# A change to a kernel

A Trainium2 kernel in raw Bass. Each change is traced through the code before it is run; then its result is given, and at the end why.

## The inputs

The reference program's inputs, by name, type and shape:

~~~text
x: float32 [6250, 256]
src: int32 [200000]
dst: int32 [200000]
L0_gnn_Wk: float32 [256, 256]
L0_gnn_bk: float32 [256]
L0_gnn_Wq: float32 [256, 256]
L0_gnn_bq: float32 [256]
L0_gnn_Wv: float32 [256, 256]
L0_gnn_bv: float32 [256]
L0_gnn_Wa: float32 [256, 256]
L0_gnn_ba: float32 [256]
L0_gnn_rel_att: float32 [8, 32, 32]
L0_gnn_rel_msg: float32 [8, 32, 32]
L0_gnn_rel_pri: float32 [8]
L0_gnn_skip: float32 []
L0_mix_kln_weight: float32 [8, 1, 32]
L0_mix_kln_bias: float32 [8, 1, 32]
L0_mix_vln_weight: float32 [8, 1, 32]
L0_mix_vln_bias: float32 [8, 1, 32]
L0_ffn_Wg: float32 [256, 8]
L0_ffn_bg: float32 [8]
L0_ffn_W1: float32 [8, 256, 1024]
L0_ffn_b1: float32 [8, 1024]
L0_ffn_W2: float32 [8, 1024, 256]
L0_ffn_b2: float32 [8, 256]
~~~

## The kernel

This version passes the check below. Parts that the changes do not touch are left out, as marked.

~~~python
from contextlib import ExitStack
import concourse.bass as bass
from concourse import mybir
F32 = mybir.dt.float32
I32 = mybir.dt.int32
U32 = mybir.dt.uint32
ALU = mybir.AluOpType
ACT = mybir.ActivationFunctionType
X = mybir.AxisListType.X
P = 128
N = 6250
E = 200000
D = 256
H = 8
DK = D // H
HALVES = D // P
NT = 50
RT = -(-N // P)
NP = NT * P
SLOTS = 8
GROUPS = 8
FAST = SLOTS * GROUPS
UNROLL = 3
BLOCKS = 13
EROWS = BLOCKS * P
SCHED = 512
SKIP = 65536.0
PASSES = -(-RT * GROUPS // UNROLL)
NEG = -1.0e30
LN_EPS = 1e-5
NE = 8
HID = 1024
HC = HID // P
TOK = 2 * P
PJ = 9
ATT = 30
SPL = 12
FFN = 12
def bcast(ap, dims):
    return ap.to_broadcast(dims)
def build(nc, a, out):
    kvd = nc.dram_tensor("kv_table", (NP, 2 * D), F32, kind="Internal").ap()
    xntd = nc.dram_tensor("xn_transposed", (NT, P, D), F32, kind="Internal").ap()
    aggd = nc.dram_tensor("aggregated", (NT, P, D), F32, kind="Internal").ap()
    rpd = nc.dram_tensor("row_pointers", ((NT + 1) * P, 1), I32, kind="Internal").ap()
    schedd = nc.dram_tensor("schedule", (SCHED, 2), I32, kind="Internal").ap()
    with ExitStack() as root:
        root.enter_context(nc.allow_non_contiguous_dma(reason="columns of a few thousand entries, once"))
        def sb(ctx, name, shape, dt=F32):
            return ctx.enter_context(nc.sbuf_tensor(name, shape, dt))
        def pb(ctx, name, shape, dt=F32):
            return ctx.enter_context(nc.psum_tensor(name, shape, dt))
        def sem(name):
            return root.enter_context(nc.semaphore(name))
        ident = sb(root, "ident", [P, P])
        ones = sb(root, "ones", [P, P])
        a_fold = sb(root, "a_fold", [P, HALVES, D])
        mix_w = sb(root, "mix_w", [P, HALVES, P])
        aba = sb(root, "aba", [P, D])
        small = sb(root, "small", [P, 16])
        alpha = small[:, 0:1]
        two_minus_alpha = small[:, 1:2]
        eps_ln = small[:, 2:3]
        zero_col = small[:, 3:4]
        valid = sb(root, "valid", [P, NT])
        att = ExitStack()
        qtab = sb(att, "qtab", [P, NT, D])
        start_f = sb(att, "start_f", [P, NT])
        deg_f = sb(att, "deg_f", [P, NT])
        counts = sb(att, "counts", [1, 4], I32)
        over_n = sb(att, "over_n", [1, 2 * NT], I32)
        sched = sb(att, "sched", [1, 2 * SCHED], I32)
        idx_tab = sb(att, "idx_tab", [P, NT * FAST], I32)
        neg_tab = sb(att, "neg_tab", [P, NT * FAST])
        pro = ExitStack()
        wq = sb(pro, "wq", [P, HALVES, D])
        wkv = sb(pro, "wkv", [P, HALVES, 2 * D])
        bias = sb(pro, "bias", [P, 3 * D])
        kln_wc = sb(pro, "kln_wc", [P, HALVES])
        kln_bc = sb(pro, "kln_bc", [P, HALVES])
        vln_wb = sb(pro, "vln_wb", [P, D])
        vln_bb = sb(pro, "vln_bb", [P, D])
        head_mask = sb(pro, "head_mask", [P, P])
        pre = ExitStack()
        w_raw = sb(pre, "w_raw", [P, 4, HALVES, D])
        b_col = sb(pre, "b_col", [P, 4, HALVES])
        rel = sb(pre, "rel", [P, 2, HALVES, P])
        pri = sb(pre, "pri", [P, HALVES])
        qdiag = sb(pre, "qdiag", [P, HALVES, P])
        adiag = sb(pre, "adiag", [P, P])
        first = sb(pre, "first", [P, BLOCKS], I32)
        first_f = sb(pre, "first_f", [P, BLOCKS])
        spread = sb(pre, "spread", [P, EROWS])
        firsts = sb(pre, "firsts", [P, EROWS])
        junk = sb(pre, "junk", [P, EROWS])
        node_i = sb(pre, "node_i", [P, NT], I32)
        node_f = sb(pre, "node_f", [P, NT])
        coarse = sb(pre, "coarse", [P, NT])
        block_f = sb(pre, "block_f", [P, NT])
        block_i = sb(pre, "block_i", [P, NT], I32)
        rows = sb(pre, "rows", [P, NT, P], I32)
        fine = sb(pre, "fine", [P, NT])
        start_i = sb(pre, "start_i", [P, NT + 1], I32)
        end_i = sb(pre, "end_i", [P, NT], I32)
        end_f = sb(pre, "end_f", [P, NT])
        slot_i = sb(pre, "slot_i", [P, FAST], I32)
        slot_f = sb(pre, "slot_f", [P, FAST])
        fpos_i = sb(pre, "fpos_i", [P, SCHED // P], I32)
        fpos = sb(pre, "fpos", [P, SCHED // P])
        window = sb(pre, "window", [P, NT, FAST], I32)
        upto = sb(pre, "upto", [NT, NT])
        tmax = sb(pre, "tmax", [NT, 1])
        tint = sb(pre, "tint", [NT, 2], I32)
        tng = sb(pre, "tng", [NT, 4])
        gend = sb(pre, "gend", [P, NT])
        grow = sb(pre, "grow", [P, NT])
        orow = sb(pre, "orow", [P, 2 * NT])
        sch_f = sb(pre, "sch_f", [P, SCHED // P, 4])
        sch_i = sb(pre, "sch_i", [P, SCHED // P, 2], I32)
        k3_i = sb(pre, "k3_i", [1, SCHED], I32)
        k3_f = sb(pre, "k3_f", [1, SCHED])
        cnt_f = sb(pre, "cnt_f", [1, 4])
        pre_ps = ExitStack()
        ps_first = pb(pre_ps, "ps_first", [P, 4, 512])
        ps_w = pb(pre_ps, "ps_w", [P, 3, 512])
        ps_small = pb(pre_ps, "ps_small", [P, 512])
        pre_ps.close()
        pre.close()
        prj = ExitStack()
        xt = sb(prj, "xt", [P, 2, D])
        st6 = sb(prj, "st6", [P, 2, 6])
        mv = sb(prj, "mv", [P, 2, 2])
        rstd = sb(prj, "rstd", [P, 2, 1])
        xn = sb(prj, "xn", [P, 2, D])
        hsum = sb(prj, "hsum", [P, 2, H])
        hss = sb(prj, "hss", [P, 2, H])
        hr = sb(prj, "hr", [P, 2, H])
        xc = sb(prj, "xc", [P, 2, D])
        sq = sb(prj, "sq", [P, 2, D])
        nh = sb(prj, "nh", [P, 2, D])
        xnt = sb(prj, "xnt", [P, 2, HALVES, P])
        kvst = sb(prj, "kvst", [P, 2, 2 * D])
        zeros = sb(prj, "zeros", [P, 512])
        s_col = sb(prj, "s_col", [P, HALVES])
        t_col = sb(prj, "t_col", [P, HALVES])
        mtmp = sb(prj, "mtmp", [P, 4, P])
        prj_ps = ExitStack()
        ps_t = pb(prj_ps, "ps_t", [P, 2, 512])
        ps_q = pb(prj_ps, "ps_q", [P, 2, 512])
        ps_kv = pb(prj_ps, "ps_kv", [P, 2, 512])
        ps_g = pb(prj_ps, "ps_g", [P, 512])
        prj_ps.close()
        prj.close()
        pro.close()
        acc = sb(att, "acc", [P, NT, D])
        m_tab = sb(att, "m_tab", [P, NT, H])
        z_tab = sb(att, "z_tab", [P, NT, H])
        kv = [sb(att, f"kv{k}", [P, SLOTS, 2 * D]) for k in range(UNROLL)]
        idx = [sb(att, f"idx{k}", [P, SLOTS], I32) for k in range(UNROLL)]
        prod = sb(att, "prod", [P, SLOTS * D])
        ex = [sb(att, f"ex{k}", [P, (SLOTS + 1) * H]) for k in range(UNROLL)]
        hmax = [sb(att, f"hmax{k}", [P, H]) for k in range(UNROLL)]
        mnew = [sb(att, f"mnew{k}", [P, H]) for k in range(UNROLL)]
        zsum = [sb(att, f"zsum{k}", [P, H]) for k in range(UNROLL)]
        o_pos = sb(att, "o_pos", [P, 2])
        o_posi = sb(att, "o_posi", [P, 1], I32)
        o_win = sb(att, "o_win", [P, SLOTS], I32)
        o_msk = sb(att, "o_msk", [P, 2, SLOTS])
        iota8 = sb(att, "iota8", [P, SLOTS])
        att_ps = ExitStack()
        ps_sum = [pb(att_ps, f"ps_sum{k}", [P, 512]) for k in range(UNROLL)]
        att_ps.close()
        att.close()
        w1 = sb(root, "w1", [P, NE, HALVES, HID])
        w2 = sb(root, "w2", [P, NE, HC, D])
        wg = sb(root, "wg", [P, HALVES, NE])
        b1 = sb(root, "b1", [P, NE * HC])
        b1r = sb(root, "b1r", [NE * HC, P])
        b2 = sb(root, "b2", [NE, D])
        bgb = sb(root, "bgb", [P, NE])
        iotae = sb(root, "iotae", [P, NE])
        fx = sb(root, "fx", [P, 2, D])
        fxnt = sb(root, "fxnt", [P, 2, HALVES, P])
        fagg = sb(root, "fagg", [P, 2, D])
        faggt = sb(root, "faggt", [P, 2, HALVES, P])
        x2 = sb(root, "x2", [P, 2, D])
        x3 = sb(root, "x3", [P, 2, D])
        x3t = sb(root, "x3t", [P, HALVES, TOK])
        fst = sb(root, "fst", [P, 2, 6])
        fmv = sb(root, "fmv", [P, 2, 2])
        frs = sb(root, "frs", [P, 2, 1])
        lg = sb(root, "lg", [P, 2, NE])
        top = sb(root, "top", [P, 2, 8])
        topi = sb(root, "topi", [P, 2, 8], U32)
        topf = sb(root, "topf", [P, 2, 8])
        gw = sb(root, "gw", [P, 2, 4])
        wd = sb(root, "wd", [P, 2, NE])
        wd2 = sb(root, "wd2", [P, 2, NE])
        wdt = sb(root, "wdt", [NE, 2, P])
        hid = sb(root, "hid", [P, 2, HC, TOK])
        ffn_ps = ExitStack()
        ps_h = pb(ffn_ps, "ps_h", [P, 4, 2, TOK])
        ps_y = pb(ffn_ps, "ps_y", [P, 2, 2, D])
        ps_a = pb(ffn_ps, "ps_a", [P, 2, D])
        ps_b = pb(ffn_ps, "ps_b", [P, 512])
        names = """pool_const w_in small_in first_in dve_pre dve_prj dve_att dve_pjl dve_attl dve_spt dve_spl dve_ffl ffn_step dve_step act_pre pe_pre
            block_ready rows_in start_ready start_out end_in window_in sched_ready sched_out sched_in prep_done
            tables_ready pool_step pool_ready
            xnt_ready kvst_ready st_free xnt_out kv_out x2_free x_in0 x_in1 x_free var_ready std_ready xn_ready xt_ps hss_ready hstd_ready
            nh_ready proj_ps gram_ps x_loaded prj_stored gram_done mix_ready
            o_idx o_winin o_kvidx o_gath o_sready o_pready o_vready o_sum att_done agg_out agg_ready left
            w_ffn w_ffns fx_in fagg_in fxn_in agt_ps agt_sb res_ps var2 std2 x3_ready x3_ps x3_sb gate_ps gate_d gate_e gate_n wd_ready wdt_ps wdt_sb
            b2_ps h_ps h_sb y_ps y_used out_ready outd in_free b1_ps ffn_const""".split()
        S = {n: sem(n) for n in names}
        idx_ready = [sem(f"idx_ready{k}") for k in range(UNROLL)]
        kv_free = [sem(f"kv_free{k}") for k in range(UNROLL)]
        gathered = [sem(f"gathered{k}") for k in range(UNROLL)]
        s_ready = [sem(f"s_ready{k}") for k in range(UNROLL)]
        p_ready = [sem(f"p_ready{k}") for k in range(UNROLL)]
        v_ready = [sem(f"v_ready{k}") for k in range(UNROLL)]
        summed = [sem(f"summed{k}") for k in range(UNROLL)]
        def chain(eng, s, i=0, per=0, first=0):
            n = [0]
            def link(ins, carry=False):
                n[0] += 1
                ins.then_inc(s, 1)
                eng.wait_ge(s, i * per + first + n[0])
                if carry:
                    eng.sem_inc(S["dve_step"], 1)
            link.n = n
            return link
# ... lines 232 to 234 left out
        def gather(pool, dst_ap, table, idx_ap, bound, s):
            pool.indirect_dma_start(out=dst_ap, out_offset=None, in_=table,
                                    in_offset=bass.IndirectOffsetOnAxis(ap=idx_ap, axis=0),
                                    bounds_check=bound, oob_is_err=False).then_inc(s, 16)
        def pool_wait(pool, s, value):
            pool.wait_ge(s, value)
            pool.sem_inc(S["pool_step"], 1)
# ... lines 242 to 289 left out
            def load(i):
                sp.dma_start(fagg[:, :, :], aggd[bass.ds(2 * i, 2)].rearrange("t p f -> p t f")).then_inc(S["fx_in"], 16)
                sp.dma_start(fxnt[:, :, :, :], xntd[bass.ds(2 * i, 2)].rearrange("t p (c f) -> p t c f", c=HALVES))\
                    .then_inc(S["fx_in"], 16)
                sp.dma_start(fx[:, :, :], a["x"][bass.ds(2 * i * P, TOK), :].rearrange("(t p) f -> p t f", p=P))\
                    .then_inc(S["fx_in"], 16)
            def store(i):
                sp.wait_ge(S["out_ready"], i + 1)
                sp.dma_start(out[bass.ds(2 * i * P, TOK), :].rearrange("(t p) f -> p t f", p=P), x2[:, :, :])\
                    .then_inc(S["outd"], 16)
                sp.wait_ge(S["outd"], 16 * i + 16)
                sp.sem_inc(S["x2_free"], 1)
# ... lines 302 to 309 left out
        def _(pool):
# ... lines 311 to 352 left out
            for s in range(SLOTS):
                g.memset(iota8[:, s:s + 1], float(s)).then_inc(S["pool_ready"], 1)
            pool.wait_ge(S["tables_ready"], 1)
            passes = pool.value_load(counts[0:1, 0:1], min_val=1, max_val=PASSES)
# ... lines 357 to 491 left out
                def up(e):
                    for q in range(HC // 2):
                        pe.wait_ge(S["h_sb"], 32 * i + 4 * e + q + 1)
                        for j in range(2):
                            c0 = (2 * q + j) * P
                            for c in range(HALVES):
                                ins = mm(ps_h[:, q, j, :], w1[:, e, c, c0:c0 + P], x3t[:, c, :],
                                         start=(c == 0), stop=(c == HALVES - 1), skip_group_check=True)
                        ins.then_inc(S["h_ps"], 1)
                def down(e):
                    pe.wait_ge(S["h_sb"], 32 * i + 4 * (e + 1) + 4)
                    pe.wait_ge(S["y_used"], 8 * i + e + 1)
                    for b in range(2):
                        for c in range(HC):
                            ins = mm(ps_y[:, e % 2, b, :], hid[:, e % 2, c, b * P:(b + 1) * P], w2[:, e, c, :],
                                     start=(c == 0), stop=(c == HC - 1))
                    ins.then_inc(S["y_ps"], 1)
# ... lines 509 to 579 left out
        def _(dve):
# ... lines 581 to 600 left out
            ts(adiag[:, :], ident[:, :], alpha, None, ALU.mult).then_inc(S["dve_pre"], 1)
            dve.wait_ge(S["pe_pre"], 3)
            v.tensor_copy(wq[:, :, :], ps_w[:, 0, :].rearrange("p (c n) -> p c n", c=HALVES))
            v.tensor_copy(wkv[:, :, 0:D], ps_w[:, 1, :].rearrange("p (c n) -> p c n", c=HALVES))
            v.tensor_copy(wkv[:, :, D:2 * D], ps_w[:, 2, :].rearrange("p (c n) -> p c n", c=HALVES))
            v.tensor_copy(a_fold[:, :, :], ps_small[:, :].rearrange("p (c n) -> p c n", c=HALVES)).then_inc(S["dve_pre"], 1)
            dve.wait_ge(S["pe_pre"], 4)
            link(v.tensor_copy(bias[:, :].rearrange("p (a n) -> p a n", a=3), ps_w[:, :, 0:D]))
            for c in range(4):
                w = min(512, EROWS - 512 * c)
                ins = v.tensor_copy(firsts[:, 512 * c:512 * c + w], ps_first[:, c, 0:w])
            link(ins)
            link(v.tensor_copy(node_f[:, :], node_i[:, :]))
            with dve.Fori(0, NT) as t:
                ts(junk[:, :], firsts[:, :], node_f[:, bass.ds(t, 1)], 0.0, ALU.is_lt, ALU.add,
                   accum_out=coarse[:, bass.ds(t, 1)]).then_inc(S["dve_att"], 1)
                dve.wait_ge(S["dve_att"], t + 1)
            link(ts(block_f[:, :], coarse[:, :], -1.0, 0.0, ALU.add, ALU.max))
            v.tensor_copy(block_i[:, :], block_f[:, :]).then_inc(S["block_ready"], 1)
            dve.wait_ge(S["rows_in"], 16 * NT)
            with dve.Fori(0, NT) as t:
                ts(junk[:, 0:P], rows[:, bass.ds(t, 1), :].rearrange("p a c -> p (a c)"), node_f[:, bass.ds(t, 1)], 0.0,
                   ALU.is_lt, ALU.add, accum_out=fine[:, bass.ds(t, 1)]).then_inc(S["dve_att"], 1)
                dve.wait_ge(S["dve_att"], NT + t + 1)
            link(stt(start_f[:, :], block_f[:, :], float(P), fine[:, :], ALU.mult, ALU.add))
            v.tensor_copy(start_i[:, 0:NT], start_f[:, :]).then_inc(S["start_ready"], 1)
            dve.wait_ge(S["end_in"], 16)
            link(v.tensor_copy(end_f[:, :], end_i[:, :]))
            link(tt(deg_f[:, :], end_f[:, :], start_f[:, :], ALU.subtract))
            ts(valid[:, :], deg_f[:, :], 0.5, None, ALU.is_gt).then_inc(S["dve_pre"], 1)
            dve.wait_ge(S["pe_pre"], 5)
            link(red(tmax[:, :], ps_small[0:NT, 0:P], X, ALU.max))
            link(ts(tint[:, 0:1], tmax[:, :], float(SLOTS - 1), None, ALU.add))
            link(ts(tint[:, 1:2], tint[:, 0:1], 3, None, ALU.logical_shift_right))
            link(v.tensor_copy(tng[:, 2:3], tint[:, 1:2]))
            link(ts(tng[:, 0:1], tng[:, 2:3], 1.0, float(GROUPS), ALU.max, ALU.min))
            link(ts(tng[:, 3:4], tng[:, 2:3], -float(GROUPS), 0.0, ALU.add, ALU.max))
            ts(tng[:, 1:2], tng[:, 3:4], 1.0, None, ALU.max).then_inc(S["dve_pre"], 1)
            dve.wait_ge(S["pe_pre"], 6)
            v.tensor_copy(gend[:, :], ps_small[:, 128:128 + NT])
            v.tensor_copy(grow[:, :], ps_small[:, 192:192 + NT])
            v.tensor_copy(orow[:, 0:NT], ps_small[:, 256:256 + NT])
            link(v.tensor_copy(orow[:, NT:2 * NT], ps_small[:, 320:320 + NT]))
            v.tensor_copy(over_n[:, 0:NT], orow[0:1, NT:2 * NT])
            link(tt(over_n[:, NT:2 * NT], orow[0:1, 0:NT], orow[0:1, NT:2 * NT], ALU.subtract))
            link(v.tensor_copy(fpos[:, :], fpos_i[:, :]))
            for c in range(SCHED // P):
                link(ts(junk[:, 0:RT], gend[:, 0:RT], fpos[:, c:c + 1], 0.0, ALU.is_le, ALU.add,
                        accum_out=sch_f[:, c, 0:1]))
                link(stt(junk[:, 0:RT], gend[:, 0:RT], fpos[:, c:c + 1], grow[:, 0:RT], ALU.is_le, ALU.mult,
                         accum_out=sch_f[:, c, 1:2]))
                link(tt(sch_f[:, c, 2:3], fpos[:, c:c + 1], sch_f[:, c, 1:2], ALU.subtract))
            link(ts(sch_f[:, :, 2], sch_f[:, :, 2], float(GROUPS - 1), None, ALU.min))
            link(stt(sch_f[:, :, 3], sch_f[:, :, 0], float(GROUPS), sch_f[:, :, 2], ALU.mult, ALU.add))
            v.tensor_copy(sch_i[:, :, 0], sch_f[:, :, 0])
            v.tensor_copy(sch_i[:, :, 1], sch_f[:, :, 3]).then_inc(S["sched_ready"], 1)
            link(v.tensor_copy(k3_f[:, :], k3_i[:, :]))
            link(ts(junk[0:1, 0:SCHED], k3_f[:, :], gend[0:1, RT - 1:RT], 0.0, ALU.is_lt, ALU.add, accum_out=cnt_f[:, 0:1]))
            link(ts(cnt_f[:, 1:2], ps_small[0:1, 384:385], 0.5, None, ALU.is_gt))
            link(v.tensor_copy(counts[:, 0:2], cnt_f[:, 0:2]))
            link(v.tensor_copy(slot_f[:, :], slot_i[:, :]))
            neg3 = neg_tab[:, :].rearrange("p (t s) -> p t s", t=NT)
            link(tt(neg3, bcast(slot_f[:, :].unsqueeze(1), [P, NT, FAST]), bcast(deg_f[:, :].unsqueeze(2), [P, NT, FAST]),
                    ALU.is_ge))
            dve.wait_ge(S["window_in"], 16 * NT)
            link(stt(idx_tab[:, :], neg_tab[:, :], SKIP, window[:, :, :].rearrange("p t s -> p (t s)"), ALU.mult, ALU.add))
            link(ts(neg_tab[:, :], neg_tab[:, :], NEG, None, ALU.mult))
            dve.wait_ge(S["sched_in"], 16)
            link(v.memset(zeros[:, :], 0.0))
            dve.sem_inc(S["x_free"], 1)
            dve.sem_inc(S["prep_done"], 1)
            pairs = range(2)
            with dve.Fori(0, NT // 2) as i:
                pl = chain(dve, S["dve_pjl"], i, PJ)
                for b in pairs:
                    dve.wait_ge(S[f"x_in{b}"], 16 * i + 16)
                    ins = v.bn_stats(st6[:, b, :], xt[:, b, :])
                pl(ins, carry=True)
                for b in pairs:
                    v.bn_aggr(mv[:, b, :], st6[:, b, :]).then_inc(S["var_ready"], 1)
                for b in pairs:
                    dve.wait_ge(S["std_ready"], 2 * i + b + 1)
                    pl(v.reciprocal(rstd[:, b, :], rstd[:, b, :]))
                    dve.wait_ge(S["var_ready"], 2 * i + b + 1)
                    ts(xn[:, b, :], xt[:, b, :], mv[:, b, 0:1], rstd[:, b, :], ALU.subtract, ALU.mult)\
                        .then_inc(S["xn_ready"], 1)
                dve.wait_ge(S["xn_ready"], 2 * i + 2)
                dve.sem_inc(S["x_free"], 1)
                xn4 = xn[:, :, :].rearrange("p b (h d) -> p b h d", h=H)
                for b in pairs:
                    ins = red(hsum[:, b, :], xn4[:, b], X, ALU.add)
                pl(ins)
                pl(ts(hsum[:, :, :], hsum[:, :, :], 1.0 / DK, None, ALU.mult))
                for b in pairs:
                    ins = tt(xc[:, b, :].rearrange("p (h d) -> p h d", h=H), xn4[:, b],
                             bcast(hsum[:, b, :].unsqueeze(2), [P, H, DK]), ALU.subtract)
                pl(ins)
                pl(tt(sq[:, :, :], xc[:, :, :], xc[:, :, :], ALU.mult))
                for b in pairs:
                    red(hss[:, b, :], sq[:, b, :].rearrange("p (h d) -> p h d", h=H), X, ALU.add)\
                        .then_inc(S["hss_ready"], 1)
                dve.wait_ge(S["hstd_ready"], 2 * i + 2)
                pl(ts(hss[:, :, :], hss[:, :, :], LN_EPS, None, ALU.add))
                pl(v.reciprocal(hr[:, :, :], hss[:, :, :]))
                dve.wait_ge(S["gram_ps"], 2 * i + 1)
                for b in pairs:
                    tt(nh[:, b, :].rearrange("p (h d) -> p h d", h=H), xc[:, b, :].rearrange("p (h d) -> p h d", h=H),
                       bcast(hr[:, b, :].unsqueeze(2), [P, H, DK]), ALU.mult).then_inc(S["nh_ready"], 1)
                for b in pairs:
                    dve.wait_ge(S["proj_ps"], 2 * i + b + 1)
                    tt(qtab[:, bass.ds(2 * i + b, 1), :].rearrange("p a f -> p (a f)"), ps_q[:, b, 0:D], bias[:, 0:D], ALU.add)
                    dve.wait_ge(S["st_free"], i + 1)
                    tt(kvst[:, b, :], ps_kv[:, b, :], bias[:, D:3 * D], ALU.add).then_inc(S["kvst_ready"], 1)
                assert pl.n[0] == PJ, pl.n[0]
            dve.wait_ge(S["gram_ps"], NT + 1)
            for c in range(HALVES):
                cs = slice(c * P, (c + 1) * P)
                sums = ps_g[:, D + c * P:D + (c + 1) * P]
                link(stt(mtmp[:, 0, :], sums, 1.0, ident[:, :], ALU.mult, ALU.mult, accum_out=s_col[:, c:c + 1]))
                link(tt(t_col[:, c:c + 1], kln_wc[:, c:c + 1], s_col[:, c:c + 1], ALU.mult))
                link(tt(mtmp[:, 0, :], ps_g[:, cs], vln_wb[:, cs], ALU.mult))
                link(ts(mtmp[:, 0, :], mtmp[:, 0, :], kln_wc[:, c:c + 1], None, ALU.mult))
                link(stt(mtmp[:, 1, :], vln_bb[:, cs], t_col[:, c:c + 1], mtmp[:, 0, :], ALU.mult, ALU.add))
                link(tt(mtmp[:, 2, :], sums, vln_wb[:, cs], ALU.mult))
                link(stt(mtmp[:, 3, :], vln_bb[:, cs], float(N), mtmp[:, 2, :], ALU.mult, ALU.add))
                link(stt(mtmp[:, 0, :], mtmp[:, 3, :], kln_bc[:, c:c + 1], mtmp[:, 1, :], ALU.mult, ALU.add))
                link(stt(mtmp[:, 1, :], mtmp[:, 0, :], 1.0 / N, head_mask[:, :], ALU.mult, ALU.mult))
                link(stt(mix_w[:, c, :], ident[:, :], two_minus_alpha, mtmp[:, 1, :], ALU.mult, ALU.add))
            dve.wait_ge(S["st_free"], NT // 2 + 1)
            dve.sem_inc(S["mix_ready"], 1)
            v.memset(m_tab[:, :, :], NEG)
            v.memset(z_tab[:, :, :], 0.0)
            v.memset(o_win[:, :], 0)
            link(v.memset(acc[:, :, :], 0.0))
            dve.sem_inc(S["tables_ready"], 1)
            def column(tab, t, w):
                return tab[:, bass.ds(t, 1), :].rearrange("p a f -> p (a f)")
            def stage(k, w, first):
                v.tensor_copy(idx[k][:, :], idx_tab[:, bass.ds(w * SLOTS, SLOTS)]).then_inc(idx_ready[k], 1)
            def scores(ln, k, t, neg, done):
                e3 = ex[k][:, 0:SLOTS * H].rearrange("p (s h) -> p s h", s=SLOTS)
                m = column(m_tab, t, H)
                ln(tt(prod[:, :].rearrange("p (s f) -> p s f", s=SLOTS), kv[k][:, :, 0:D],
                      bcast(qtab[:, bass.ds(t, 1), :], [P, SLOTS, D]), ALU.mult))
                ln(red(ex[k][:, 0:SLOTS * H], prod[:, :].rearrange("p (a d) -> p a d", d=DK), X, ALU.add))
                ln(tt(e3, e3, bcast(neg.unsqueeze(2), [P, SLOTS, H]), ALU.add))
                ln(red(hmax[k][:, :], e3.rearrange("p s h -> p h s"), X, ALU.max))
                ln(tt(mnew[k][:, :], hmax[k][:, :], m, ALU.max))
                tt(ex[k][:, SLOTS * H:], m, mnew[k][:, :], ALU.subtract)
                ln(tt(e3, e3, bcast(mnew[k][:, :].unsqueeze(1), [P, SLOTS, H]), ALU.subtract))
                ts(m, mnew[k][:, :], 1.0, None, ALU.mult).then_inc(done, 1)
            def weigh(ln, k, t, ready, value, done):
                e3 = ex[k][:, 0:SLOTS * H].rearrange("p (s h) -> p s h", s=SLOTS)
                z = column(z_tab, t, H)
                v4 = kv[k][:, :, D:2 * D].rearrange("p s (h d) -> p s h d", h=H)
                dve.wait_ge(ready, value)
                tt(v4, v4, bcast(e3.unsqueeze(3), [P, SLOTS, H, DK]), ALU.mult).then_inc(done, 1)
                red(zsum[k][:, :], e3.rearrange("p s h -> p h s"), X, ALU.add)
                ln(tt(z, z, ex[k][:, SLOTS * H:], ALU.mult))
                ln(tt(z, z, zsum[k][:, :], ALU.add))
            def add_up(ln, k, t, ready, value):
                o = column(acc, t, D)
                o3 = o.rearrange("p (h d) -> p h d", h=H)
                ln(tt(o3, o3, bcast(ex[k][:, SLOTS * H:].unsqueeze(2), [P, H, DK]), ALU.mult))
                dve.wait_ge(ready, value)
                ln(tt(o, o, ps_sum[k][:, 0:D], ALU.add))
            def entry(f):
                t = dve.value_load(sched[0:1, bass.ds(2 * f, 1)], min_val=0, max_val=NT - 1)
                w = dve.value_load(sched[0:1, bass.ds(2 * f + 1, 1)], min_val=0, max_val=NT * GROUPS - 1)
                return t, w
            passes = dve.value_load(counts[0:1, 0:1], min_val=1, max_val=PASSES)
            for k in range(UNROLL):
                w = dve.value_load(sched[0:1, 2 * k + 1:2 * k + 2], min_val=0, max_val=NT * GROUPS - 1)
                stage(k, w, True)
            with dve.Fori(0, passes) as i:
                ln = chain(dve, S["dve_attl"], i, ATT)
                ent = [entry(i * UNROLL + k) for k in range(UNROLL)]
                nxt = [entry(i * UNROLL + UNROLL + k)[1] for k in range(UNROLL)]
                def front(k):
                    t, w = ent[k]
                    dve.wait_ge(gathered[k], 16 * SLOTS * i + 16 * SLOTS)
                    scores(ln, k, t, neg_tab[:, bass.ds(w * SLOTS, SLOTS)], s_ready[k])
                    stage(k, nxt[k], False)
                    dve.wait_ge(s_ready[k], i + 1)
                def back(k):
                    weigh(ln, k, ent[k][0], p_ready[k], i + 1, v_ready[k])
                def total(k):
                    add_up(ln, k, ent[k][0], summed[k], i + 1)
                front(0)
                front(1)
                back(0)
                front(2)
                back(1)
                total(0)
                back(2)
                total(1)
                total(2)
                assert ln.n[0] == ATT, ln.n[0]
            flag = dve.value_load(counts[0:1, 1:2], min_val=0, max_val=1)
            with dve.If(flag > 0):
                with dve.Fori(0, NT) as t:
                    n = dve.value_load(over_n[0:1, bass.ds(t, 1)], min_val=1, max_val=E // SLOTS + 1)
                    n0 = dve.value_load(over_n[0:1, bass.ds(t + NT, 1)], min_val=0, max_val=E // SLOTS + NT)
                    lt = chain(dve, S["dve_spt"], t, 2)
                    lt(ts(o_pos[:, 0:1], start_f[:, bass.ds(t, 1)], float(FAST), None, ALU.add))
                    lt(ts(o_pos[:, 1:2], deg_f[:, bass.ds(t, 1)], -float(FAST), None, ALU.add), carry=True)
                    with dve.Fori(0, n) as i:
                        ln = chain(dve, S["dve_spl"], n0 + i, SPL)
                        v.tensor_copy(o_posi[:, :], o_pos[:, 0:1]).then_inc(S["o_idx"], 1)
                        ln(ts(o_msk[:, 0, :], iota8[:, :], o_pos[:, 1:2], None, ALU.is_ge))
                        ts(o_msk[:, 1, :], o_msk[:, 0, :], NEG, None, ALU.mult)
                        dve.wait_ge(S["o_winin"], 16 * (n0 + i) + 16)
                        stt(idx[0][:, :], o_msk[:, 0, :], SKIP, o_win[:, :], ALU.mult, ALU.add).then_inc(S["o_kvidx"], 1)
                        ts(o_pos[:, 0:1], o_pos[:, 0:1], float(SLOTS), None, ALU.add)
                        ln(ts(o_pos[:, 1:2], o_pos[:, 1:2], -float(SLOTS), None, ALU.add))
                        dve.wait_ge(S["o_gath"], 16 * SLOTS * (n0 + i) + 16 * SLOTS)
                        scores(ln, 0, t, o_msk[:, 1, :], S["o_sready"])
                        weigh(ln, 0, t, S["o_pready"], n0 + i + 1, S["o_vready"])
                        add_up(ln, 0, t, S["o_sum"], n0 + i + 1)
                        assert ln.n[0] == SPL, ln.n[0]
            link(ts(z_tab[:, :, :], z_tab[:, :, :], 0.5, None, ALU.max))
            link(v.reciprocal(z_tab[:, :, :], z_tab[:, :, :]))
            link(tt(z_tab[:, :, :], z_tab[:, :, :], bcast(valid[:, :].unsqueeze(2), [P, NT, H]), ALU.mult))
            acc4 = acc[:, :, :].rearrange("p t (h d) -> p (t h) d", h=H)
            link(tt(acc4, acc4, bcast(z_tab[:, :, :].rearrange("p t h -> p (t h)").unsqueeze(2), [P, NT * H, DK]), ALU.mult))
            dve.sem_inc(S["att_done"], 1)
            dve.wait_ge(S["agg_ready"], 1)
            dve.wait_ge(S["ffn_const"], 2)
            dve.wait_ge(S["w_ffns"], 64)
            link(v.tensor_copy(iotae[:, :], topi[:, 0, :]))
            dve.sem_inc(S["y_used"], 2)
            dve.sem_inc(S["ffn_step"], 1)
            with dve.Fori(0, NT // 2) as i:
                ln = chain(dve, S["dve_ffl"], i, FFN)
                dve.wait_ge(S["res_ps"], i + 1)
                dve.wait_ge(S["fx_in"], 48 * i + 48)
                dve.wait_ge(S["x2_free"], i + 1)
                ln(tt(x2[:, :, :], ps_a[:, :, :], fx[:, :, :], ALU.add))
                dve.sem_inc(S["in_free"], 1)
                ln(tt(x2[:, :, :], x2[:, :, :], bcast(aba[:, :].unsqueeze(1), [P, 2, D]), ALU.add))
                for b in pairs:
                    ins = v.bn_stats(fst[:, b, :], x2[:, b, :])
                ln(ins, carry=True)
                v.bn_aggr(fmv[:, 0, :], fst[:, 0, :])
                v.bn_aggr(fmv[:, 1, :], fst[:, 1, :]).then_inc(S["var2"], 1)
                dve.wait_ge(S["std2"], i + 1)
                ln(v.reciprocal(frs[:, :, :], frs[:, :, :]))
                for b in pairs:
                    ins = ts(x3[:, b, :], x2[:, b, :], fmv[:, b, 0:1], frs[:, b, :], ALU.subtract, ALU.mult)
                ins.then_inc(S["x3_ready"], 1)
                dve.wait_ge(S["gate_ps"], i + 1)
                ln(tt(lg[:, :, :], ps_b[:, 64:64 + 2 * NE].rearrange("p (b e) -> p b e", b=2),
                      bcast(bgb[:, :].unsqueeze(1), [P, 2, NE]), ALU.add), carry=True)
                for b in pairs:
                    ins = v.max(top[:, b, :], lg[:, b, :])
                ln(ins, carry=True)
                for b in pairs:
                    v.max_index(topi[:, b, :], top[:, b, :], lg[:, b, :])
                tt(gw[:, :, 0:1], top[:, :, 1:2], top[:, :, 0:1], ALU.subtract).then_inc(S["gate_d"], 1)
                dve.wait_ge(S["gate_d"], i + 1)
                ln(v.tensor_copy(topf[:, :, :], topi[:, :, :]))
                dve.wait_ge(S["gate_e"], i + 1)
                ln(ts(gw[:, :, 2:3], gw[:, :, 1:2], 1.0, None, ALU.add))
                ln(v.reciprocal(gw[:, :, 3:4], gw[:, :, 2:3]))
                ln(tt(gw[:, :, 2:3], gw[:, :, 1:2], gw[:, :, 3:4], ALU.mult))
                for b in pairs:
                    ts(wd[:, b, :], iotae[:, :], topf[:, b, 0:1], gw[:, b, 3:4], ALU.is_equal, ALU.mult)
                    ins = ts(wd2[:, b, :], iotae[:, :], topf[:, b, 1:2], gw[:, b, 2:3], ALU.is_equal, ALU.mult)
                ln(ins)
                tt(wd[:, :, :], wd[:, :, :], wd2[:, :, :], ALU.add).then_inc(S["wd_ready"], 1)
                dve.wait_ge(S["wd_ready"], i + 1)
                for e in range(NE):
                    dve.wait_ge(S["y_ps"], 8 * i + e + 1)
                    for b in pairs:
                        ins = stt(x2[:, b, :], ps_y[:, e % 2, b, :], wd[:, b, e:e + 1], x2[:, b, :], ALU.mult, ALU.add)
                    ins.then_inc(S["y_used"], 1)
                    dve.wait_ge(S["y_used"], 8 * i + e + 3)
                dve.wait_ge(S["b2_ps"], i + 1)
                ln(tt(x2[:, :, :], x2[:, :, :], ps_a[:, :, :], ALU.add))
                dve.sem_inc(S["out_ready"], 1)
                dve.sem_inc(S["ffn_step"], 1)
                assert ln.n[0] == FFN, ln.n[0]
def kernel(**inputs):
    import numpy as np
    import concourse.bacc as bacc
    from concourse.bass_utils import run_bass_kernel_spmd as run
    nc = bacc.Bacc("TRN2", target_bir_lowering=False, num_devices=1)
    arrays = {k: np.ascontiguousarray(v) for k, v in inputs.items()}
    arrays["x"] = np.concatenate([arrays["x"], np.zeros((NP - N, D), arrays["x"].dtype)])
    arrays["src"] = np.concatenate([arrays["src"], np.zeros(FAST, arrays["src"].dtype)]).reshape(-1, 1)
    arrays["dst"] = np.concatenate([arrays["dst"], np.full(EROWS * P - E, 1 << 20, arrays["dst"].dtype)]).reshape(EROWS, P)
    for k in arrays:
        if "ln_" in k:
            arrays[k] = arrays[k].reshape(-1)
    arrays["L0_gnn_skip"] = arrays["L0_gnn_skip"].reshape(1)
    dram = {k: nc.dram_tensor(k, v.shape, mybir.dt.from_np(v.dtype), kind="ExternalInput").ap() for k, v in arrays.items()}
    out = nc.dram_tensor("out", (NP, D), F32, kind="ExternalOutput").ap()
    build(nc, dram, out)
    r = run(nc, [arrays], core_ids=[0])
    return r.results[0]["out"][:N]
~~~

## The check

Each version is built for the chip and then run in the instruction-level simulator with its race detector on. The run must end, and the outputs must be finite and agree with the reference within bounds. A version can fail by a data race, a semaphore race, a deadlock, NaN or inf, wrong values, a read of memory that it has not written, or a refusal by the build. The simulator fills memory that was never written with NaN and refuses most reads of bytes that still belong to an earlier tile.

## Change 1, to the kernel above

~~~diff
--- before.py
+++ after.py
@@ -18,7 +18,7 @@
 RT = -(-N // P)
 NP = NT * P
 SLOTS = 8
-GROUPS = 8
+GROUPS = 2
 FAST = SLOTS * GROUPS
 UNROLL = 3
 BLOCKS = 13
~~~

### Trace

1. One hunk: `GROUPS = 8` becomes 2. `FAST` falls from 64 to 16. `PASSES` falls from ceil(49*8/3)=131 to ceil(98/3)=33. Touched: `idx_tab`, `neg_tab`, `slot_i`, `slot_f`, `window`, the padding of `src`, the clamps on `tng` and `sch_f`, the `value_load` bounds, the start `o_pos`, and every address allocated after `idx_tab` in `att`.

2. Is the schedule still in range? `tng[:, 0:1]` is clamped to 1..2, so 49 tiles give at most 98 entries. `counts[0]` counts k3 values below `gend[RT-1]`; if k3 steps by `UNROLL`, as `PASSES` implies, that is 33, equal to `max_val`. The last pass i=32 reads entries 96..98, and the look-ahead reads 99..101, below `SCHED`=512. Entry 98 lies past the total: t=49, remainder capped at `GROUPS - 1`=1, w=49*2+1=99, exactly `NT * GROUPS - 1`. The slice is [792, 800) of an 800-wide table. In range.

3. Does a middle entry name the right slots? Tile 20 with two groups everywhere: f=40 gives t=20, cumulative 40, remainder 0, w=40, columns 320..327. `idx_tab` is laid out as t*16+s, and 20*16=320. f=41 gives 328..335. Both factors come from the same constant.

4. The mean degree is 200000/6250=32, so most nodes now exceed 16. Are edges 16 and up dropped? `tng[:, 3:4]` becomes max(ng-2, 0). For a tile whose largest degree is 47, ng=(47+7)>>3=6 and the overflow is 4. The flag comes from `ps_small[0:1, 384:385]`; its matmul is left out, but `> 0.5` fits a sum of overflows. `with dve.If(flag > 0)` is then taken. It starts at `start_f + FAST` with remainder `deg_f - FAST`, and each trip moves both by 8. Degree 47: remainders 31, 23, 15, 7; the last trip keeps iota 0..6. All 47 edges are counted once.

5. Do the overflow counters agree across tiles? `over_n[NT:]` is the inclusive sum minus the own count, so n0=0, then 4, and so on. Each tile has at least one trip, tile 49 included, matching `min_val=1`. The chain in a trip: mask 1, position 1, `scores` 6, `weigh` 2, `add_up` 2, giving 12=`SPL`. For `dve_spt`, two links per tile match t*2. About 220 trips raise `o_gath` to about 28000, against 128*33 for the main gathers.

6. Could buffers race on this path? Trip n writes `o_posi`, and the previous window gather had been waited on through `o_winin`. `idx[0]` is rewritten after the previous `o_gath` wait. `kv[0]` was read by the summing engine, and `o_sum` was waited on in `add_up`. The new `m` is written with `o_sready`; `weigh` waits `o_pready`, whose producer is in left-out lines. `o_msk[:, 1, :]` has no link of its own, but the linked `o_pos` instruction follows it in the queue. The Trainium skill says VectorE is strict FIFO, and a wait on a later instruction of that engine covers it. The final `stage` of the main loop also writes `idx[0]`.

7. Values for nodes of small degree: every overflow slot has -1e30, so mnew stays m and the exponential is 0. Degree 0 gives exp(0)=1 and finite sums; `valid` zeroes them. Masked indices are at least 65536, above the 6400 table rows, so the gather skips them and leaves finite stale rows, provided `kv` was initialised in left-out lines.

8. Source padding: a fast window starts at most at E and takes 16, ending at E+16, the padded length. A live overflow start is below E and takes 8. Starts of dead lanes rest on a bound in left-out lines.

9. Addresses: the `att` tables shrink by 2*9600 bytes and `window` by 9600, so space falls. `acc` moves from about 81.7 KB past the `att` base to about 62.5 KB, where `w1` (65536 bytes) now also covers its start. Could `w1` load while `acc` is stored? `w2` already covered `acc`, and `agg_out`, `agg_ready` and `left` exist for this handoff; the waiting lines are left out, so no fault is shown. `iota8`, written by GpSimd before `tables_ready`, sits about 113 KB above the start of `acc`, beyond `pre`, which has shrunk.

10. Weighing: all printed constants scale together, and the overflow path recovers edges past 16, only more slowly. The riskiest new access is the `kv[0]` use in the overflow loop, closed by `dve.wait_ge(S["o_gath"], 16 * SLOTS * (n0 + i) + 16 * SLOTS)`. Residual risk is the unseen side of that path and the moved `acc`. The forecast is a pass.

Verdict before the run: it passes the check (chance of passing: 75 in 100).

### Result

The version failed with a data race.

~~~text
RaceCondition: Single-core race (core 0)
READ(iota8) without proper synchronization with prior op WRITE(iota8) which is Pool instruction #223, but this READ is only synchronized with Pool instructions through #222.
Prior Instruction I-584 :  PL Memset out=[dt.float32@iota8_set:[[8, 128], [1, 1]]] mode=Const constant=0  update:S[pool_ready]++1
Current Instruction I-2664 : DVE TensorScalarPtr out=[dt.float32@o_msk_set:[[16, 128], [1, 8]]] in=[dt.float32@iota8_set:[[8, 128], [1, 8]], dt.float32@o_pos_set+1:[[2, 128], [1, 1]]] op0=AluOpType.is_ge reverse0=False op1=AluOpType.bypass reverse1=False apply_transpose=False is_tensor_scalar_addr=False is_scalar_tensor_tensor=False is_tensor_tensor_scan=False negate_second_output=False  update:S[dve_spl]++1
~~~

## Trying a fix

The message says that the DVE read of `iota8` into `o_msk` is ordered only after Pool instruction #222, while #223 is the memset of constant 0, the first of the eight in `for s in range(SLOTS)`. Each raises `pool_ready`, but no printed DVE line waits on it; `o_winin` follows Pool's DMA, which need not wait for a memset. `GROUPS = 2` makes `FAST` 16, so nodes with more edges enter `If(flag > 0)`, the only printed reader of `iota8`; before, that branch was likely not taken. DVE needs a completion signal from behind all eight memsets. Left-out lines may use `pool_ready`, so its increments stay. One further Pool memset to its own tile, with its own semaphore, supplies the signal.

~~~diff
--- before.py
+++ after.py
@@ -168,4 +168,5 @@
         o_msk = sb(att, "o_msk", [P, 2, SLOTS])
         iota8 = sb(att, "iota8", [P, SLOTS])
+        iota_mark = sb(att, "iota_mark", [P, 1])
         att_ps = ExitStack()
         ps_sum = [pb(att_ps, f"ps_sum{k}", [P, 512]) for k in range(UNROLL)]
@@ -211,5 +212,5 @@
             o_idx o_winin o_kvidx o_gath o_sready o_pready o_vready o_sum att_done agg_out agg_ready left
             w_ffn w_ffns fx_in fagg_in fxn_in agt_ps agt_sb res_ps var2 std2 x3_ready x3_ps x3_sb gate_ps gate_d gate_e gate_n wd_ready wdt_ps wdt_sb
-            b2_ps h_ps h_sb y_ps y_used out_ready outd in_free b1_ps ffn_const""".split()
+            b2_ps h_ps h_sb y_ps y_used out_ready outd in_free b1_ps ffn_const iota_ready""".split()
         S = {n: sem(n) for n in names}
         idx_ready = [sem(f"idx_ready{k}") for k in range(UNROLL)]
@@ -353,4 +354,5 @@
             for s in range(SLOTS):
                 g.memset(iota8[:, s:s + 1], float(s)).then_inc(S["pool_ready"], 1)
+            g.memset(iota_mark[:, :], 0.0).then_inc(S["iota_ready"], 1)
             pool.wait_ge(S["tables_ready"], 1)
             passes = pool.value_load(counts[0:1, 0:1], min_val=1, max_val=PASSES)
@@ -797,4 +799,5 @@
                 total(2)
                 assert ln.n[0] == ATT, ln.n[0]
+            dve.wait_ge(S["iota_ready"], 1)
             flag = dve.value_load(counts[0:1, 1:2], min_val=0, max_val=1)
             with dve.If(flag > 0):
~~~

The new memset follows all eight in Pool's queue, so its completion covers them, and DVE waits for it before the branch. Pool issues it before it waits on `tables_ready`, so no cycle arises. `pool_ready` keeps its counts, and the small tile fits behind `iota8`. DVE's wait also orders its bytes before `att_done` and the reuse by `w1` and `w2`. The remaining risk is a second fault on the overflow path, whose Pool, ScalarE and TensorE sides are mostly left out. Chance of passing: 77 in 100.

The patched version passed the check.

The run confirms that DVE's wait on `iota_ready` orders the `iota8` reads and that the overflow path then passes; the patched version was not run on a chip. It cures the fault and keeps `GROUPS = 2`. It costs a semaphore, a one-column tile and a memset, and DVE waits even where the flag is 0. That left-out lines need the `pool_ready` increments stays a guess, untested by the run. The remark on reuse by `w1` and `w2` does not hold if tensors are laid out in allocation order: those two end about 131 KB past the `att` base, while `iota_mark` lies about 176 KB past it.

## Why change 1 failed

The deciding rule comes from the message: a read of another engine's write needs a chain of waits, or a barrier, from that write's completion. The Trainium skill's page "GPSIMD Engine Reference" agrees that completion gates only what waits on the instruction's semaphore. A wait on a later Pool memset serves too: each core takes its instructions in order, and completion needs all eight cores.

With `GROUPS = 8` the lines stand equally unordered. Likely no degree exceeded 64, so the flag stayed 0 and the read never ran.

On a chip no guarantee orders the pair, yet the memsets are issued before the whole attention loop. Actual damage is not run and unclear.

The trace in hindsight. Step 9 went wrong. It called `iota8` "written by GpSimd before `tables_ready`" and looked only at its address. Program order before Pool's own `pool.wait_ge(S["tables_ready"], 1)` tells VectorE nothing, since VectorE is the one that increments that semaphore.

Step 6 checked buffers of the newly taken path but omitted `iota8`. Looking for a consumer of `pool_ready` in the printed VectorE code, which includes the stretch from `tables_ready` to the read, would have found none. Step 10 then ranked the `kv[0]` gather as riskiest, although that access has its own wait, and the patched version passes with it unchanged.

Step 2 also slips on entry 98. If `grow` holds each tile's group count, as its use suggests, the remainder is 98 - 98 = 0 and w is 98, not 99. It remains in range. Step 4 correctly found that the overflow branch becomes live.

To carry over. When a changed constant makes a previously skipped runtime branch execute, list every operand first read inside it, constants set up by another engine included. For each, find a wait on the reading engine that the completion increment of the write, or, if the write is compute and not a DMA, of a later compute instruction (not a DMA) or explicit drain in the writer's in-order queue, feeds, directly or through a chain of waits on other engines.
